# A change to a kernel

A Trainium2 kernel in raw Bass. Each change is traced through the code before it is run; then its result is given, and at the end why.

## The inputs

From the reference program:

~~~python
kernel_name = 'mk_recurrent_d2_jaxref_r8_3c6b36'
~~~

The reference program's inputs, by name, type and shape:

~~~text
L0_attn_x: float32 [4, 512, 256]
L0_attn_W_q: float32 [256, 256]
L0_attn_W_kv: float32 [256, 256]
L0_attn_W_o: float32 [256, 256]
L0_ffn_router_w: float32 [64, 256]
L0_ffn_w_gate: float32 [64, 256, 96]
L0_ffn_w_up: float32 [64, 256, 96]
L0_ffn_w_down: float32 [64, 96, 256]
L1_attn_norm_w: float32 [256]
L1_attn_wq: float32 [2048, 256]
L1_attn_wk: float32 [2048, 256]
L1_attn_wv: float32 [2048, 256]
L1_attn_wo: float32 [256, 2048]
L1_attn_qA: float32 [16, 256]
L1_attn_qB: float32 [2048, 16]
L1_attn_kA: float32 [16, 256]
L1_attn_kB: float32 [2048, 16]
L1_attn_vA: float32 [16, 256]
L1_attn_vB: float32 [2048, 16]
L1_attn_oA: float32 [16, 2048]
L1_attn_oB: float32 [256, 16]
L1_ffn_gate_w: float32 [16, 256]
L1_ffn_sgate_w: float32 [1, 256]
L1_ffn_w13: float32 [16, 352, 256]
L1_ffn_w2: float32 [16, 256, 176]
L1_ffn_shared_gate_up_w: float32 [1408, 256]
L1_ffn_shared_down_w: float32 [256, 704]
~~~

## The kernel

This version passes the check below. Parts that the changes do not touch are left out, as marked.

~~~python
from contextlib import ExitStack
import concourse.bass as bass
import numpy as np
from concourse import mybir
F32 = mybir.dt.float32
BF16 = mybir.dt.bfloat16
U32 = mybir.dt.uint32
I32 = mybir.dt.int32
ALU = mybir.AluOpType
ACT = mybir.ActivationFunctionType
AX = mybir.AxisListType
P = 128
T = 2048
NB, SEQ, D = 4, 512, 256
NT = T // P
TPB = SEQ // P
DC = D // P
# ... lines 18 to 21 left out
SLOTS = E0 * CAP
FULL = 8192
H1, DH, RANK, WIN = 16, 128, 16, 64
GH = 4
NG = H1 // GH
# ... lines 27 to 34 stand in the diff
def constants():
    s = np.arange(P)
    c = {}
    c["ident"] = np.eye(P)
    c["tri"] = (s[:, None] <= s[None, :])
    c["tri_strict"] = (s[:, None] < s[None, :])
    c["iota"] = np.tile(s[None, :], (P, 1))
    c["pid"] = s[:, None]
    c["tile_id"] = np.tile(np.arange(NT)[None, :], (P, 1))
    n = np.arange(HD0)
    f = np.zeros((HD0, HD0))
    f[:, 0] = 0.25
    f[:, 8] = 0.25 * (-1.0) ** n
    for k in range(1, 8):
        f[:, k] = np.sqrt(2 / HD0) * np.cos(2 * np.pi * k * n / HD0)
        f[:, 8 + k] = np.sqrt(2 / HD0) * np.sin(2 * np.pi * k * n / HD0)
    back = f / 4 / np.sqrt(2)
    back[:, 0], back[:, 8] = f[:, 0] / 4, f[:, 8] / 4
    c["fwd"] = np.kron(np.eye(H0), f)
    c["back"] = np.kron(np.eye(H0), back)
    theta = (1.0 / 10000.0 ** (np.arange(DH // 2, dtype=np.float32) / np.float32(DH // 2))).astype(np.float32)
    ang = (np.arange(SEQ, dtype=np.float32)[None, :] * theta[:, None]).astype(np.float64)
    c["cos"] = np.concatenate([np.cos(ang), np.cos(ang)], 0)
    c["sin"] = np.concatenate([-np.sin(ang), np.sin(ang)], 0)
    q, k = s[:, None], np.arange(KW)[None, :] - WIN
    seen = (k <= q) & (k >= q - WIN + 1)
    c["mask_first"] = np.where(seen & (k >= 0), 0.0, -1e30)
    c["mask"] = np.where(seen, 0.0, -1e30)
    return {name: np.ascontiguousarray(a, dtype=np.float32) for name, a in c.items()}
def build(nc, io, dbg):
    ctx = ExitStack()
    with ctx:
        def sb(name, shape, dt=F32):
            return ctx.enter_context(nc.sbuf_tensor(name, shape, dt))
        def sem(name):
            return ctx.enter_context(nc.semaphore(name))
        def dram(name, shape, dt=F32):
            return nc.dram_tensor(name, shape, dt, kind="ExternalOutput" if name in dbg else "Internal").ap()
        xn_d = dram("xn_d", (T, D))
        y0_d = dram("y0_d", (SLOTS, D))
        wqk_d = dram("wqk_d", (NG, P, 2, DC, 512))
        xn2_d = dram("xn2_d", (T, D))
        y1_d = dram("y1_d", (XSLOTS, D))
        hT_d = dram("hT_d", (NT, P, DC, P))
        xT_d = dram("xT_d", (NT, P, DC, P))
# ... lines 80 to 88 left out
        x_sb = sb("x_sb", [P, NT, D])
        s_sb = sb("s_sb", [P, NT, D])
# ... lines 91 to 107 left out
        w4 = sb("w4", [P, NT, K1])
        gate1 = sb("gate1", [P, NT])
# ... lines 110 to 112 left out
        arena = sb("arena", [P, ARENA])
# ... lines 114 to 116 left out
            def take(self, parts, *shape, dt=F32):
                n = int(np.prod(shape))
                words = n if dt in (F32, U32, I32) else (n + 1) // 2
                a = arena[0:parts, self.at:self.at + words]
                self.at += words
                assert self.at <= ARENA, self.at
                if dt is not F32:
                    a = a.bitcast(dt)
                if len(shape) == 2:
                    a = a.rearrange("p (a b) -> p a b", a=shape[0])
                if len(shape) == 3:
                    a = a.rearrange("p (a b c) -> p a b c", a=shape[0], b=shape[1])
                if len(shape) == 4:
                    a = a.rearrange("p (a b c d) -> p a b c d", a=shape[0], b=shape[1], c=shape[2])
                return a
        ps = [ctx.enter_context(nc.psum_tensor(f"ps{k}", [P, 512], F32)) for k in range(8)]
        turn = {e: sem(f"turn_{e}") for e in ("pe", "act", "dve", "pool", "sp")}
        stage = sem("stage")
        STAGES = [0]
        def rest(eng, name):
            eng.sem_inc(turn[name], 1)
# ... lines 138 to 140 left out
        CR = 2
        def done(eng, s, t, per=1, cr=CR):
            eng.wait_ge(s, (t + 1 + cr) * per)
        def free(eng, s, t, per=1, cr=CR):
            eng.wait_ge(s, (t + 1) * per)
        AHEAD = 4
        LORA_ORDER = (2, 0, 1)
        def upto(eng, s, k):
            eng.wait_ge(s, k + 1 + AHEAD)
        names = {}
        def loop_sem(name, by, per=1, cr=CR):
            s = sem(name)
            names.setdefault(by, []).append((s, per * cr))
            return s
        class Landed:
            def __init__(self, name, n=1, buffers=2):
                self.s = [loop_sem(f"{name}{u}", "sp", 16 * n, 1) for u in range(buffers)]
                self.n, self.buffers = n, buffers
            def done(self, eng, t, u):
                eng.wait_ge(self.s[u], 16 * self.n // self.buffers * (t - u) + 32 * self.n)
            def free(self, eng, t, u):
                eng.wait_ge(self.s[u], 16 * self.n // self.buffers * (t - u) + 16 * self.n)
        consts_in, w0_in, wvo_in, wqk_in, lora_in, w0_mm = (
            sem(n) for n in ("consts_in", "w0_in", "wvo_in", "wqk_in", "lora_in", "w0_mm"))
        lora_mm, lora_add, lora_scaled, wqk_out = (sem(n) for n in ("lora_mm", "lora_add", "lora_scaled", "wqk_out"))
        x_in = sem("x_in")
        var_ready, std_ready, stats_ready = sem("var_ready"), sem("std_ready"), sem("stats_ready")
# ... lines 168 to 176 left out
        nrm_sq = sem("nrm_sq")
        chosen0, counted0, exp0_in, exp0_done, table0_in, table0_mm = (
            sem(n) for n in ("chosen0", "counted0", "exp0_in", "exp0_done", "table0_in", "table0_mm"))
# ... lines 180 to 188 left out
        xg_in = [sem(f"xg_in{u}") for u in range(4)]
# ... lines 190 to 199 left out
        yg_in = [sem(f"yg_in{u}") for u in range(2)]
        zeroed = sem("zeroed")
# ... lines 202 to 205 left out
        ohhi_ready, tab_tiles = sem("ohhi_ready"), sem("tab_tiles")
        xn2_ready = loop_sem("xn2_ready", "act")
        xn2_kept = loop_sem("xn2_kept", "dve")
        xn2_out = Landed("xn2_out")
        tr5_ps = loop_sem("tr5_ps", "pe")
        tr5_rd = loop_sem("tr5_rd", "act")
        tr5_out = Landed("tr5_out", 2)
        lg5_ps = loop_sem("lg5_ps", "pe")
        lg5_rd = loop_sem("lg5_rd", "dve")
        chosen, counted, ranked, exp5_in, exp5_done, table_in, table_mm = (
            sem(n) for n in ("chosen", "counted", "ranked", "exp5_in", "exp5_done", "table_in", "table_mm"))
        tabs_in = sem("tabs_in")
        h_in = Landed("h_in", 2)
# ... lines 219 to 236 left out
        w13_in = sem("w13_in")
        ic7_ready = loop_sem("ic7_ready", "pool", 1, AHEAD)
        xs_in = [sem(f"xs_in{u}") for u in range(4)]
# ... lines 240 to 242 left out
        sg1_ready = loop_sem("sg1_ready", "act", 1, AHEAD)
        h1_ready = loop_sem("h1_ready", "dve", 1, AHEAD)
        h1T_ps = loop_sem("h1T_ps", "pe", 1, AHEAD)
        h1T_rd = loop_sem("h1T_rd", "act", 1, AHEAD)
        y1_ps = loop_sem("y1_ps", "pe", 1, AHEAD)
# ... lines 248 to 261 stand in the diff
        g1_ready = loop_sem("g1_ready", "act")
        fin_ready = loop_sem("fin_ready", "dve")
        out_done = Landed("out_done")
        NC0 = NT * K0
        R1 = Region()
# ... lines 267 to 295 left out
        R1.at = at_ohe
        tab_rhs = R1.take(P, NC0, 2 * PAIRS, dt=BF16)
        R1.at = at_prod
        ohlo = R1.take(P, NC0, P, dt=BF16)
        R1.at = at_prod
        assert R1.at <= at_ohhi
        R1.at = at_ohhi
        mk0 = R1.take(P, NT, E0, dt=BF16)
        R1.at = at_prod
        ohs = [R1.take(P, NT, K0 // 2, E0, dt=BF16), R1.take(P, NT, K0 // 4, E0, dt=BF16)]
        R1.at = at_s2
# ... lines 307 to 310 left out
        R1.at = at_ohe
# ... lines 312 to 332 left out
        R5.at = at_end_w
# ... lines 334 to 339 left out
        lg5 = R5.take(P, 2, E1 + 1)
        mx5 = R5.take(P, 2, 8)
        mi5 = R5.take(P, 2, 8, dt=U32)
        lgA = R5.take(P, NT, E1 + 1)
        mxA = R5.take(P, NT, K1)
        idA = R5.take(P, NT, K1)
        end_of_4 = R5.at
        R5.at = 0
        exA = R5.take(P, NT, E1)
        zA = R5.take(P, NT)
        sgA = R5.take(P, NT)
        ohA = R5.take(P, NT, K1, E1, dt=BF16)
        mkA = R5.take(P, NT, E1, dt=BF16)
        cnt = [R5.take(P, NT, E1) for _ in range(3)]
        rank = R5.take(P, NT, E1)
        ntl_i = R5.take(P, E1, dt=I32)
        ntl = [R5.take(P, E1) for _ in range(3)]
        prodA = R5.take(P, NT, K1, E1)
        dstA = R5.take(P, NT * K1)
        tileA = R5.take(P, NT * K1)
        dstI = R5.take(P, NT * K1, dt=I32)
        loA = R5.take(P, NT * K1, dt=I32)
        hiA = R5.take(P, NT * K1, dt=I32)
        ohhiA = R5.take(P, NT * K1, XT, dt=BF16)
        tab5 = R5.take(P, NT * K1, 2 * XT, dt=BF16)
        tab5f = R5.take(P, XT)
        etmp = R5.take(1, XT, E1)
        etf = R5.take(1, XT)
        assert R5.at <= at_end_w
        R5.at = at_end_w + 2 * K0
        ohloA = R5.take(P, NT * K1, P, dt=BF16)
        R6 = Region()
        qk_c = R6.take(P, 2, SEQ)
        qk_s = R6.take(P, 2, SEQ)
        qr = R6.take(P, 2, SEQ)
        kr = R6.take(P, 2, WIN + SEQ)
        vv = [R6.take(P, TPB, GH * DH) for _ in range(2)]
        sm = R6.take(P, TPB, KW)
        mn = R6.take(P, TPB)
        pp = [R6.take(P, TPB, 2 * P) for _ in range(2)]
        rs = R6.take(P, TPB)
# ... lines 381 to 387 stand in the diff
        mask1 = R6.take(P, KW)
# ... lines 389 to 397 stand in the diff
        y1s = wv_flat[:, 4 * D:8 * D].rearrange("p (u d) -> p u d", u=4)
        yr = wv_flat[:, 8 * D:16 * D].rearrange("p (u k d) -> p u k d", u=2, k=K1)
        xsT = wo_flat[:, 0:4 * D].rearrange("p (u c n) -> p u c n", u=4, c=DC)
        mix1 = wo_flat[:, 4 * D:6 * D].rearrange("p (u d) -> p u d", u=2)
# ... lines 402 to 408 stand in the diff
        h1 = sb("h1", [P, 2, F1])
        block = ctx.enter_context(nc.Block())
        NPAIR = NB * NG // 2
        def by_pairs(eng, body):
# ... lines 413 to 418 stand in the diff
                with eng.Fori(0, GT // 2) as i:
                    for u in range(2):
                        t = GT * g + 2 * i + u
                        if g < NT // GT:
# ... lines 423 to 429 left out
        def over_tiles(eng, body):
            body(0, 0, first=True)
            with eng.Fori(0, NT // 2 - 1) as i:
                body(2 * i + 1, 1)
                body(2 * i + 2, 0)
            body(NT - 1, 1, last=True)
        def flat(a):
            return a.rearrange("p a b -> p (a b)")
        def row(a):
            return a.rearrange("p a b -> p (a b)")
        def credit(eng, name):
            for s, n in names.get(name, []):
                eng.sem_inc(s, n)
        def pipelined(front, back, eng):
            front(0, 0)
            with eng.Fori(0, NT // 2 - 1) as i:
# ... lines 446 to 453 left out
        def _(sp):
            credit(sp, "sp")
            sp.dma_start(x_sb[:, :, :], io["x"].rearrange("(n p) d -> p n d", p=P)).then_inc(x_in, 16)
            for k, name in enumerate(("wq0", "wkv0", "wo0T")):
                sp.dma_start(w0_raw[:, k], io[name].rearrange("(c p) n -> p c n", p=P)).then_inc(w0_in, 16)
            sp.dma_start(fwd, io["fwd"].rearrange("(c p) n -> p c n", p=P)).then_inc(w0_in, 16)
            sp.dma_start(back, io["back"].rearrange("(c p) n -> p c n", p=P)).then_inc(w0_in, 16)
            for t, name in ((ident, "ident"), (tri, "tri"), (iota, "iota"), (pid, "pid"), (tile_id, "tile_id"), (norm_w, "norm_w")):
                sp.dma_start(t[:, :], io[name]).then_inc(consts_in, 16)
            sp.dma_start(rtT[:, :, :], io["rtT"].rearrange("(c p) n -> p c n", p=P)).then_inc(consts_in, 16)
            sp.dma_start(gtT[:, :, :], io["gtT"].rearrange("(c p) n -> p c n", p=P)).then_inc(consts_in, 16)
            sp.dma_start(wv_sb[:, :, :], io["wvT"].rearrange("(c p) n -> p c n", p=P)).then_inc(wvo_in, 16)
            sp.dma_start(wo_sb[:, :, :], io["woT"].rearrange("(h p) n -> p h n", p=P)).then_inc(wvo_in, 16)
# ... lines 467 to 475 left out
            def load_experts(j, u):
                upto(sp, y0_ps, j - 4)
                for g, name in ((0, "w_gate"), (1, "w_up")):
                    sp.dma_start(wgu_e[:, u, 4 * g:4 * g + 4, :],
                                 io[name][bass.ds(2 * j, 2)].rearrange("e (c p) f -> p (e c) f", p=P)).then_inc(we_in.s[u], 16)
                sp.dma_start(wd_e[:, u], io["w_down"][bass.ds(2 * j, 2)].rearrange("e f d -> f e d")).then_inc(we_in.s[u], 16)
# ... lines 482 to 487 left out
            with sp.Fori(0, PAIRS // 4 - 1) as i:
# ... lines 489 to 491 left out
            for k in range(4):
                if k == 0:
                    load_experts(PAIRS - 1, 3)
                    sp.dma_start(lora_oa, io["oA"]).then_inc(lora_in, 16)
                    sp.dma_start(lora_ob, io["oBT"]).then_inc(lora_in, 16)
                    for j, (an, bn) in ((2, ("vA", "vBT")), (0, ("qA", "qBT")), (1, ("kA", "kBT"))):
                        sp.dma_start(lora_a[:, j], io[an]).then_inc(lora_in, 16)
                        sp.dma_start(lora_b[:, j], io[bn]).then_inc(lora_in, 16)
                    for j, wn in enumerate(("wqT", "wkT")):
                        sp.dma_start(wqk_raw[:, j], io[wn].rearrange("(c p) n -> p c n", p=P)).then_inc(wqk_in, 16)
                store_outputs(PAIRS - 4 + k, k)
            for u in range(4):
                y0_out.done(sp, PAIRS - 4 + u, u)
            stage_end(sp, 3)
            for dst, name in ((cos, "cos"), (sin, "sin"), (mask0, "mask_first"), (mask1, "mask")):
                sp.dma_start(dst, io[name]).then_inc(tabs_in, 16)
            with sp.Fori(0, NT // 2) as i:
                for u in range(2):
                    t = 2 * i + u
                    done(sp, xn2_ready, t)
                    sp.dma_start(xn2_d[bass.ds(t * P, P), :], xn2[:, u]).then_inc(xn2_out.s[u], 16)
                    done(sp, tr5_rd, t)
                    sp.dma_start(hT_d[bass.ds(t, 1)].rearrange("a p c n -> p (a c) n"), tr5[:, u, 0]).then_inc(tr5_out.s[u], 16)
                    sp.dma_start(xT_d[bass.ds(t, 1)].rearrange("a p c n -> p (a c) n"), tr5[:, u, 1]).then_inc(tr5_out.s[u], 16)
            for u in range(2):
                xn2_out.done(sp, NT - 2 + u, u)
                tr5_out.done(sp, NT - 2 + u, u)
            def load_group(n, g, b, gg):
                sp.dma_start(wqk[gg], wqk_d[bass.ds(g, 1)].rearrange("a p s c n -> p (a s) c n")).then_inc(h_in.s[gg], 16)
                sp.dma_start(hT[gg], hT_d[bass.ds(b * TPB, TPB)].rearrange("n p c t -> p n c t")).then_inc(h_in.s[gg], 16)
            sp.wait_ge(wqk_out, 16 * 8)
# ... lines 523 to 528 stand in the diff
                    load_group(2 * i + gg, 2 * (i % 2) + gg, i // 2, gg)
            stage_end(sp, 5)
# ... lines 531 to 541 stand in the diff
                    upto(sp, y1_rd, j)
                    sp.dma_start(y1_d[bass.ds(j * P, P), :], y1s[:, u]).then_inc(y1_out.s[u], 16)
            for u in range(4):
                y1_out.done(sp, XT - 4 + u, u)
            sp.sem_inc(y1_kept, 1)
# ... lines 547 to 560 stand in the diff
        def _(pe):
            credit(pe, "pe")
            pe.wait_ge(consts_in, 16 * 8)
            pe.wait_ge(w0_in, 80)
            for m in range(DC):
# ... lines 566 to 574 left out
            def front(t, u):
                done(pe, xn_ready, t)
                free(pe, xnT_rd, t)
# ... lines 578 to 580 left out
            def back_(t, u):
                done(pe, xnT_rd, t)
                free(pe, lg_rd, t)
                for c in range(DC):
                    pe.matmul(ps[4 + u][:, 0:E0], xnT[:, u, c], rtT[:, c, :], start=(c == 0), stop=(c == DC - 1))
                free(pe, qkv_rd, t)
# ... lines 587 to 591 left out
            def running_sum(b, tt):
                t = TPB * b + tt
# ... lines 594 to 596 left out
                for j in range(tt):
                    pe.matmul(out, ones[:, :], row(qkv[:, bass.ds(TPB * b + j, 1), D:2 * D]), start=(j == 0), stop=False)
                pe.matmul(out, tri[:, :], row(qkv[:, bass.ds(t, 1), D:2 * D]), start=(tt == 0), stop=True).then_inc(cum_ps, 1)
            def spectral(b, last_batch):
                for tt in range(TPB):
                    t, u = TPB * b + tt, tt % 2
# ... lines 603 to 704 left out
            pe.matmul(ps[5][:, 0:NT * E1], ones_bf[:, :], flat(mkA), start=True, stop=True).then_inc(counted, 1)
# ... lines 706 to 745 left out
            def attend(h, n, gg, hh):
# ... lines 747 to 749 left out
                for q in range(TPB):
# ... lines 751 to 759 left out
            def output(n, g, gg, valued):
                upto(pe, ot_rd, n * GH + GH - 1)
                upto(pe, v_rd, (n + valued) * TPB + TPB - 1)
# ... lines 763 to 770 left out
            h_in.done(pe, 0, 0)
            project(0, 0, 0)
            for q in range(TPB):
                values(0, 0, 0, q)
            project(1, 0, 1)
            upto(pe, v_rd, TPB - 1)
            scores(0, 0)
            def pair(i, last_pair):
                for k in range(2 * GH):
# ... lines 780 to 787 left out
                    elif not last_pair:
                        values(n + 1, 2 * ((i + 1) % 2), 0, hh)
                    attend(h, n, gg, hh)
                    if hh == GH - 1:
# ... lines 792 to 797 stand in the diff
            def rows_in(i, j, u):
                pe.wait_ge(xs_in[u], 16 * (i + 1))
                upto(pe, xsT_rd, j - 2)
                for c in range(DC):
                    last = pe.transpose(ps[u % 2][:, c * P:(c + 1) * P], xs[:, u, c * P:(c + 1) * P], ident[:, :])
                last.then_inc(xsT_ps, 1)
            def up_proj(e, lhs, bank):
                for c in range(DC):
                    last = pe.matmul(ps[bank][:, 0:2 * F1], lhs[:, c], w13[:, c, bass.ds(e, 1), :].rearrange("p a f -> p (a f)"),
                                     start=(c == 0), stop=(c == DC - 1))
                return last
            def turn_h(u):
                pe.transpose(ps[4 + u][:, 0:P], h1[:, u, 0:P], ident[:, :])
                return pe.transpose(ps[4 + u][0:F1 - P, P:2 * P], h1[:, u, P:F1], ident[:, :])
            def down_proj(e, u, bank, start, stop):
                pe.matmul(ps[bank][:, 0:D], h1T[:, u, 0:P], w2a[:, bass.ds(e, 1), :].rearrange("p a d -> p (a d)"),
                          start=start, stop=False)
                return pe.matmul(ps[bank][:, 0:D], h1T[0:F1 - P, u, P:2 * P],
                                 w2b[:, bass.ds(e, 1), :].rearrange("p a d -> p (a d)"), start=False, stop=stop)
            def routed_up(e, j, u):
                upto(pe, xsT_rd, j)
                upto(pe, h1_ready, j - 2)
                up_proj(e, xsT[:, u], 2 + u % 2).then_inc(gu1_ps, 1)
            def routed(i, k, last_tiles):
# ... lines 822 to 826 left out
                upto(pe, h1_ready, j)
                upto(pe, h1T_rd, j - 2)
                turn_h(k % 2).then_inc(h1T_ps, 1)
                if not (last_tiles and k == 3):
                    routed_up(e, j + 1, (k + 1) % 4)
                e = expert_of(j)
                upto(pe, h1T_rd, j)
                upto(pe, y1_rd, j - 2)
                down_proj(e, k % 2, 6 + k % 2, True, True).then_inc(y1_ps, 1)
# ... lines 836 to 875 stand in the diff
            act.wait_ge(var_ready, 1)
            nc.scalar.activation(tmpa, var, ACT.Sqrt).then_inc(std_ready, 1)
            stage_end(act, 0)
            def normed(t, u):
                free(act, xnT_ps, t)
                xn_stored.free(act, t, u)
                nc.scalar.activation(xn[:, u], row(x_sb[:, bass.ds(t, 1), :]), ACT.Identity,
                                     bias=nmr[:, bass.ds(t, 1)], scale=rstd[:, bass.ds(t, 1)]).then_inc(xn_ready, 1)
            def turned(t, u):
                done(act, xnT_ps, t)
                free(act, qkv_ps, t)
                nc.scalar.activation(flat(xnT[:, u]), ps[u][:, 0:D], ACT.Copy).then_inc(xnT_rd, 1)
            def qkv_out(t, u):
                done(act, qkv_ps, t)
                nc.scalar.activation(row(qkv[:, bass.ds(t, 1), :]), ps[2 + u][:, :], ACT.Copy).then_inc(qkv_rd, 1)
# ... lines 891 to 894 left out
            with act.Fori(0, NT // 2 - 2) as i:
# ... lines 896 to 906 left out
            done(act, ss_ready, NT - 1)
# ... lines 908 to 913 left out
            def spectral(b, last_batch):
                for tt in range(TPB):
                    t, u = TPB * b + tt, tt % 2
# ... lines 917 to 922 left out
                    nc.scalar.activation(row(s_sb[:, bass.ds(t, 1), :]), ps[4 + u][:, 0:D], ACT.Copy).then_inc(s0_rd, 1)
# ... lines 924 to 938 left out
            def gate_out(j, u):
                upto(act, gu_ps, j)
                upto(act, hm_ready, j - 4)
                nc.scalar.activation(sg0[:, u], ps[2 + u % 2][0:F0, 0:P], ACT.Silu).then_inc(sg_ready, 1)
# ... lines 943 to 962 left out
            def finish(t, u):
                done(act, mix_done, t)
                nc.scalar.activation(mix[:, u], mix[:, u], ACT.Silu).then_inc(g_ready, 1)
# ... lines 966 to 983 left out
            def follow(t, u):
# ... lines 985 to 992 left out
                tr5_out.free(act, t, u)
                free(act, lg5_ps, t)
# ... lines 995 to 998 left out
            nc.scalar.activation(flat(w4[:, :, :]), flat(w4[:, :, :]), ACT.Exp)
            nc.scalar.activation(sgA, lgA[:, :, E1], ACT.Exp, scale=-1.0)
# ... lines 1001 to 1009 left out
            def value_out(n, gg, q):
                upto(act, v_ps, n * TPB + q)
                nc.scalar.activation(vv[gg][:, q], ps[2][:, :], ACT.Copy).then_inc(v_rd, 1)
            def exponentials(h, u):
# ... lines 1014 to 1016 left out
                for q in range(TPB):
# ... lines 1018 to 1021 left out
            for q in range(TPB):
# ... lines 1023 to 1030 left out
                    if not (last_pair and k == 2 * GH - 1):
                        exponentials(h + 1, (k + 1) % 2)
                    if not (last_pair and gg):
                        value_out(n + 1, 1 - gg, hh)
            by_pairs(act, pair)
# ... lines 1036 to 1041 stand in the diff
                nc.scalar.activation(flat(xsT[:, u]), ps[u % 2][:, 0:D], ACT.Copy).then_inc(xsT_rd, 1)
            def gate_out(s_in, s_free, s_out, j, u):
                upto(act, s_in, j)
                upto(act, s_free, j - 2)
                nc.scalar.activation(sg1[:, u], ps[2 + u][:, 0:F1], ACT.Silu).then_inc(s_out, 1)
            def h_out(s_in, s_free, s_out, j, u):
                upto(act, s_in, j)
                upto(act, s_free, j - 2)
                nc.scalar.activation(h1T[:, u, 0:P], ps[4 + u][:, 0:P], ACT.Copy)
                nc.scalar.activation(h1T[0:F1 - P, u, P:2 * P], ps[4 + u][0:F1 - P, P:2 * P], ACT.Copy)
                act.drain().then_inc(s_out, 1)
            def routed(i, k, last_tiles):
# ... lines 1054 to 1056 left out
                h_out(h1T_ps, y1_ps, h1T_rd, j, k % 2)
                if not (last_tiles and k == 3):
                    gate_out(gu1_ps, h1_ready, sg1_ready, j + 1, (k + 1) % 2)
            rows_out(0, 0)
            rows_out(1, 1)
            gate_out(gu1_ps, h1_ready, sg1_ready, 0, 0)
            with act.Fori(0, XT // 4 - 1) as i:
                for k in range(4):
# ... lines 1065 to 1091 stand in the diff
            credit(dve, "dve")
            nc.vector.memset(ones[:, :], 1.0)
            nc.vector.memset(ones_bf[:, :], 1.0)
            dve.wait_ge(w0_mm, 1)
            for m in range(DC):
# ... lines 1097 to 1102 left out
            def statistics(at, times):
                dve.drain()
                nc.vector.tensor_tensor(tmpa[:, at], stat6[:, at, 1], stat6[:, at, 4], ALU.subtract)
                nc.vector.tensor_tensor(nmr[:, at], stat6[:, at, 1], stat6[:, at, 4], ALU.add)
                nc.vector.tensor_tensor(var[:, at], stat6[:, at, 2], stat6[:, at, 5], ALU.add)
                dve.drain()
                nc.vector.tensor_tensor(tmpa[:, at], tmpa[:, at], tmpa[:, at], ALU.mult)
                nc.vector.tensor_scalar(var[:, at], var[:, at], 1.0 / D, LN_EPS, ALU.mult, ALU.add)
                dve.drain()
                nc.vector.scalar_tensor_tensor(var[:, at], tmpa[:, at], 0.25, var[:, at], ALU.mult, ALU.add).then_inc(var_ready, 1)
# ... lines 1113 to 1115 left out
                nc.vector.scalar_tensor_tensor(nmr[:, at], nmr[:, at], -0.5, rstd[:, at], ALU.mult, ALU.mult)
            with dve.Fori(0, NT) as t:
                nc.vector.bn_stats(row(stat6[:, bass.ds(t, 1), :]), row(x_sb[:, bass.ds(t, 1), :]))
            statistics(slice(0, NT), 1)
            stage_end(dve, 0)
            def front(t, u):
                done(dve, qkv_ps, t)
# ... lines 1123 to 1125 left out
                nc.vector.tensor_copy(row(lgA0[:, bass.ds(t, 1), :]), lg[:, u])
                dve.drain()
                nc.vector.max_index(mi[:, u], mx[:, u], lg[:, u])
                nc.vector.tensor_copy(row(mxA0[:, bass.ds(t, 1), :]), mx[:, u])
                dve.drain()
                nc.vector.tensor_copy(idA0[:, bass.ds(t * K0, K0)], mi[:, u])
            def back_(t, u):
                done(dve, sq_ready, t)
                nc.vector.tensor_reduce(row(ss[:, bass.ds(t, 1), :]), sq[:, u].rearrange("p (g d) -> p g d", d=HD0), AX.X, ALU.add)\
# ... lines 1135 to 1201 left out
            def h_product(j, u):
                upto(dve, sg_ready, j)
                upto(dve, y0_ps, j - 4)
                nc.vector.tensor_tensor(hm0[:, u], ps[2 + u % 2][0:F0, P:2 * P], sg0[:, u], ALU.mult).then_inc(hm_ready, 1)
# ... lines 1206 to 1229 left out
            def finish(t, u):
# ... lines 1231 to 1235 left out
                nc.vector.bn_stats(row(stat6[:, bass.ds(t, 1), :]), row(x_sb[:, bass.ds(t, 1), :])).then_inc(x1_done, 1)
            def between(g):
# ... lines 1238 to 1253 left out
                for n in range(8 * g, 8 * g + 8):
# ... lines 1255 to 1260 left out
                    nc.vector.scalar_tensor_tensor(a, ps[4 + n % 4][:, :], 1.0 / RANK, a, ALU.mult, ALU.add).then_inc(lora_add, 1)
            def follow(t, u):
                done(dve, xn2_ready, t)
                nc.vector.tensor_copy(row(s_sb[:, bass.ds(t, 1), :]), xn2[:, u]).then_inc(xn2_kept, 1)
                done(dve, lg5_ps, t)
                nc.vector.tensor_copy(lg5[:, u], ps[2 + u][:, 0:E1 + 1]).then_inc(lg5_rd, 1)
# ... lines 1267 to 1335 left out
            nc.vector.tensor_tensor(ohhiA, iota_bf[:, 0:XT].unsqueeze(1).to_broadcast([P, NT * K1, XT]),
                                    hiA.unsqueeze(2).to_broadcast([P, NT * K1, XT]), ALU.is_equal).then_inc(ohhi_ready, 1)
# ... lines 1338 to 1359 left out
            def cosine(h, s):
                upto(dve, proj_mm, 2 * h + s)
                upto(dve, rope_done, 2 * h + s - 2)
                nc.vector.tensor_tensor(qk_c[:, s], ps[s][:, :], cos, ALU.mult).then_inc(cos_rd, 1)
            def turned(h, u, s):
# ... lines 1365 to 1367 left out
                nc.vector.tensor_tensor(dst, qk_c[:, s], qk_s[:, s], ALU.add).then_inc(rope_done, 1)
            def masked(h):
# ... lines 1370 to 1372 left out
                for q in range(TPB):
                    mask = mask0 if q == 0 else mask1
                    nc.vector.tensor_tensor_reduce(out=sm[:, q], in0=ps[3 + q // 2][:, (q % 2) * KW:(q % 2 + 1) * KW], in1=mask,
                                                   scale=-SCALE, scalar=3e38, op0=ALU.add, op1=ALU.min,
# ... lines 1377 to 1394 left out
            def pair(i, last_pair):
                for k in range(2 * GH):
# ... lines 1397 to 1412 left out
                    if hh == GH - 1:
                        for half in range(2):
                            upto(dve, op_ps, 2 * n + half)
                            a = s_sb[:, bass.ds(i // 2 * TPB + 2 * half, 2), :]
                            nc.vector.tensor_tensor(a, ps[2 if half == 0 else 7][:, :].rearrange("p (a d) -> p a d", a=2), a, ALU.add)\
                                .then_inc(op_rd, 1)
# ... lines 1419 to 1424 stand in the diff
                nc.vector.tensor_tensor(h1[:, u], sg1[:, u], ps[2 + u][:, F1:2 * F1], ALU.mult).then_inc(s_out, 1)
            def routed(i, k, last_tiles):
                j = 4 * i + k
                if not (last_tiles and k == 3):
                    product(sg1_ready, h1T_ps, h1_ready, j + 1, (k + 1) % 2)
                upto(dve, y1_ps, j)
                y1_out.free(dve, j, k)
                nc.vector.tensor_copy(y1s[:, k], ps[6 + k % 2][:, 0:D]).then_inc(y1_rd, 1)
            product(sg1_ready, h1T_ps, h1_ready, 0, 0)
            with dve.Fori(0, XT // 4 - 1) as i:
                for k in range(4):
# ... lines 1436 to 1480 stand in the diff
            stage_end(pool, 0)
            with pool.Fori(0, NT // 2) as i:
                for u in range(2):
                    t = 2 * i + u
                    done(pool, qkv_rd, t)
                    free(pool, ss_ready, t)
                    a = row(qkv[:, bass.ds(t, 1), :])
                    rest(pool, "pool")
                    nc.gpsimd.tensor_tensor(sq[:, u], a, a, ALU.mult).then_inc(sq_ready, 1)
            stage_end(pool, 1)
            def normalise(t, u):
                a = row(qkv[:, bass.ds(t, 1), :]).rearrange("p (h k) -> p h k", k=HD0)
                nc.gpsimd.tensor_tensor(a, a, row(ss[:, bass.ds(t, 1), :]).unsqueeze(2).to_broadcast([P, 2 * H0, HD0]), ALU.mult)\
                    .then_inc(qkn_ready, 1)
            def products(t, u):
# ... lines 1496 to 1499 left out
                q = row(qkv[:, bass.ds(t, 1), 0:D])
                q4, c4, a4, b4, y4 = v4(q), v4(cs[:, u]), v4(pa), v4(pb), v4(yy[:, u])
                nc.gpsimd.tensor_tensor(pa, q, cs[:, u], ALU.mult)
                nc.gpsimd.tensor_tensor(b4[:, :, 0], q4[:, :, 1], c4[:, :, 0], ALU.mult)
                nc.gpsimd.tensor_tensor(b4[:, :, 1], q4[:, :, 0], c4[:, :, 1], ALU.mult)
                pool.drain()
                nc.gpsimd.tensor_tensor(y4[:, :, 0], a4[:, :, 0], a4[:, :, 1], ALU.subtract)
                nc.gpsimd.tensor_tensor(y4[:, :, 1], b4[:, :, 0], b4[:, :, 1], ALU.add)
# ... lines 1508 to 1512 left out
            with pool.Fori(0, NT // 2 - 1) as i:
# ... lines 1514 to 1519 left out
            with pool.Fori(0, PAIRS // 4) as i:
# ... lines 1521 to 1530 left out
            with pool.Fori(0, NT // 2) as i:
                for u in range(2):
# ... lines 1533 to 1535 left out
                    nc.gpsimd.tensor_copy(ic4[:, u * K0:(u + 1) * K0].rearrange("p a b -> p (a b)"),
                                          row(dest[:, bass.ds(t, 1), :])).then_inc(ic4_ready, 1)
# ... lines 1538 to 1547 left out
            def sine(h):
                for s in range(2):
                    upto(pool, swap_rd, 2 * h + s)
                    rest(pool, "pool")
                    nc.gpsimd.tensor_tensor(qk_s[:, s], qk_s[:, s], sin, ALU.mult).then_inc(sin_done, 1)
            def normalized(h, u):
# ... lines 1554 to 1556 left out
                nc.gpsimd.tensor_tensor(a, a, ri.unsqueeze(2).to_broadcast([P, TPB, KW]), ALU.mult).then_inc(pn_done, 1)
# ... lines 1558 to 1569 left out
            with pool.Fori(0, XT // 4) as i:
# ... lines 1571 to 1579 left out
            with pool.Fori(0, NT // 2) as i:
                for u in range(2):
                    t = 2 * i + u
                    free(pool, sum_done, t)
                    rest(pool, "pool")
                    nc.gpsimd.tensor_copy(ic8[:, u], row(dest1[:, bass.ds(t, 1), :])).then_inc(ic8_ready, 1)
                    done(pool, ic8_ready, t)
                    rest(pool, "pool")
                    for k in range(K1):
                        pool.indirect_dma_start(yr[:, u, k], None, y1_d, bass.IndirectOffsetOnAxis(ap=ic8[:, u, k:k + 1], axis=0)).then_inc(yr_in[u], 16)
DEBUG = ()
def kernel(**inputs):
# ... lines 1592 to 1602 stand in the diff
        "rtT": a["L0_ffn_router_w"].T, "w_gate": a["L0_ffn_w_gate"], "w_up": a["L0_ffn_w_up"], "w_down": a["L0_ffn_w_down"],
        "norm_w": a["L1_attn_norm_w"].reshape(DC, P).T,
        "wqT": a["L1_attn_wq"].T, "wkT": a["L1_attn_wk"].T, "wvT": a["L1_attn_wv"].T, "woT": a["L1_attn_wo"].T,
# ... lines 1606 to 1612 stand in the diff
    nc = bacc.Bacc("TRN2", target_bir_lowering=False, num_devices=1)
    io = {k: nc.dram_tensor(f"in_{k}", v.shape, F32, kind="ExternalInput").ap() for k, v in laid.items()}
    io["out"] = nc.dram_tensor("out", (T, D), F32, kind="ExternalOutput").ap()
    build(nc, io, DEBUG)
    r = run_bass_kernel_spmd(nc, [{f"in_{k}": v for k, v in laid.items()}], core_ids=[0])
    return r.results[0]["out"].reshape(NB, SEQ, D)
~~~

## The check

Each version is built for the chip and then run in the instruction-level simulator with its race detector on. The run must end, and the outputs must be finite and agree with the reference within bounds. A version can fail by a data race, a semaphore race, a deadlock, NaN or inf, wrong values, a read of memory that it has not written, or a refusal by the build. The simulator fills memory that was never written with NaN and refuses most reads of bytes that still belong to an earlier tile.

## Change 1, to the kernel above

~~~diff
--- before.py
+++ after.py
@@ -27,8 +27,7 @@
 SCALE = DH ** -0.5
 RMS_EPS = 1e-6
 E1, K1, F1, FS = 16, 4, 176, 704
-NS = FS // F1
-EA = E1 + NS
+FC = -(-FS // P)
 XT = T * K1 // P + E1
 XSLOTS = XT * P
 KW = P + WIN
@@ -248,14 +247,14 @@
         y1_rd = loop_sem("y1_rd", "dve", 1, AHEAD)
         y1_out = Landed("y1_out", 1, 4)
         y1_kept = sem("y1_kept")
-        xT_in = Landed("xT_in", 1, 4)
-        xT_used = loop_sem("xT_used", "pe", 1, AHEAD)
+        shared_in = sem("shared_in")
+        xb_in = [sem(f"xb_in{u}") for u in range(2)]
+        xb_used = loop_sem("xb_used", "pe", 1, AHEAD)
         gus_ps = loop_sem("gus_ps", "pe", 1, AHEAD)
         sgs_ready = loop_sem("sgs_ready", "act", 1, AHEAD)
         hs_ready = loop_sem("hs_ready", "dve", 1, AHEAD)
-        hsT_ps = loop_sem("hsT_ps", "pe", 1, AHEAD)
-        hsT_rd = loop_sem("hsT_rd", "act", 1, AHEAD)
         ys_ps = loop_sem("ys_ps", "pe", 1, AHEAD)
+        ys_rd = loop_sem("ys_rd", "dve", 1, AHEAD)
         ic8_ready = loop_sem("ic8_ready", "pool")
         yr_in = [sem(f"yr_in{u}") for u in range(2)]
         sum_done = loop_sem("sum_done", "dve")
@@ -381,7 +380,9 @@
         ri = R6.take(P, TPB)
         pT = R6.take(P, 2, 2 * KW)
         oT = [R6.take(P, GH, SEQ) for _ in range(2)]
+        R6_gap = R6.at
         R6.at = max(R6.at, end_of_4)
+        R6_tail = R6.at
         cos = R6.take(P, SEQ)
         sin = R6.take(P, SEQ)
         mask0 = R6.take(P, KW)
@@ -389,9 +390,17 @@
         wqk = [R6.take(P, 2, DC, 512) for _ in range(2)]
         hT = [R6.take(P, TPB, DC, P) for _ in range(2)]
         R7 = Region()
-        w13 = R7.take(P, DC, EA, 2 * F1)
-        w2a = R7.take(P, EA, D)
-        w2b = R7.take(F1 - P, EA, D)
+        w13 = R7.take(P, DC, E1, 2 * F1)
+        w2a = R7.take(P, E1, D)
+        R7.at = max(R7.at, R6_gap)
+        sgw = R7.take(P, DC, 2 * FS)
+        sdw = R7.take(P, FC, D)
+        xb = R7.take(P, 2, TPB, DC, P)
+        assert R7.at <= R6_tail
+        hsT = R7.take(P, FC, SEQ)
+        w2b = R7.take(F1 - P, E1, D)
+        sgs = R7.take(P, 2, SEQ)
+        sh0 = R7.take(P, TPB, D)
         wv_flat = wv_sb[:, :, :].rearrange("p c n -> p (c n)")
         wo_flat = wo_sb[:, :, :].rearrange("p h n -> p (h n)")
         xs = wv_flat[:, 0:4 * D].rearrange("p (u d) -> p u d", u=4)
@@ -402,7 +411,6 @@
         h1T = wo_flat[:, 8 * D:10 * D].rearrange("p (u n) -> p u n", u=2)
         g1 = wo_flat[:, 10 * D:12 * D].rearrange("p (u d) -> p u d", u=2)
         fin = wo_flat[:, 6 * D:8 * D].rearrange("p (u d) -> p u d", u=2)
-        xT = wo_flat[:, 12 * D:16 * D].rearrange("p (u c n) -> p u c n", u=4, c=DC)
         ic7 = sb("ic7", [P, 4], U32)
         ic8 = sb("ic8", [P, 2, K1], U32)
         sg1 = sb("sg1", [P, 2, F1])
@@ -413,6 +421,7 @@
             with eng.Fori(0, NPAIR - 1) as i:
                 body(i, False)
             body(NPAIR - 1, True)
+        RESULT_AFTER = ((None, None, 0, 1), (1, 2, 3, 4))
         GT = 4
         def by_groups(eng, begin, finish, between, follow):
             for g in range(NT // GT + 1):
@@ -523,6 +532,13 @@
             for gg in range(2):
                 load_group(gg, gg, 0, gg)
             stage_end(sp, 4)
+            def load_batch(b):
+                sp.dma_start(xb[:, b % 2], xT_d[b * TPB:(b + 1) * TPB].rearrange("n p c t -> p n c t")).then_inc(xb_in[b % 2], 16)
+            load_batch(0)
+            load_batch(1)
+            sp.dma_start(sgw, io["sguT"].rearrange("(c p) f -> p c f", p=P)).then_inc(shared_in, 16)
+            sp.dma_start(sdw[:, 0:FC - 1], io["sdT"][0:(FC - 1) * P, :].rearrange("(c p) d -> p c d", p=P)).then_inc(shared_in, 16)
+            sp.dma_start(sdw[0:FS - (FC - 1) * P, FC - 1], io["sdT"][(FC - 1) * P:FS, :]).then_inc(shared_in, 16)
             with sp.Fori(1, NPAIR) as i:
                 for gg in range(2):
                     upto(sp, proj_mm, 2 * GH * (2 * i + gg - 1) - 1)
@@ -531,11 +547,8 @@
             sp.dma_start(w13, io["w13T"].rearrange("(c p) e f -> p c e f", p=P)).then_inc(w13_in, 16)
             sp.dma_start(w2a, io["w2T"][:, 0:P, :].rearrange("e f d -> f e d")).then_inc(w13_in, 16)
             sp.dma_start(w2b, io["w2T"][:, P:F1, :].rearrange("e f d -> f e d")).then_inc(w13_in, 16)
-            def load_xT(t, u):
-                upto(sp, xT_used, t - 4)
-                sp.dma_start(xT[:, u], xT_d[bass.ds(t, 1)].rearrange("a p c n -> p (a c) n")).then_inc(xT_in.s[u], 16)
-            for t in range(3):
-                load_xT(t, t)
+            upto(sp, xb_used, 0)
+            load_batch(2)
             with sp.Fori(0, XT // 4) as i:
                 for u in range(4):
                     j = 4 * i + u
@@ -547,14 +560,13 @@
             def store_out(t, u):
                 done(sp, fin_ready, t)
                 sp.dma_start(io["out"][bass.ds(t * P, P), :], fin[:, u]).then_inc(out_done.s[u], 16)
-            with sp.Fori(0, NT // 4 - 1) as i:
-                for k in range(4):
-                    load_xT(4 * i + k + 3, (k + 3) % 4)
-                    store_out(4 * i + k, k % 2)
-            for k in range(4):
-                if k == 0:
-                    load_xT(NT - 1, 3)
-                store_out(NT - 4 + k, k % 2)
+            for t in range(TPB):
+                store_out(t, t % 2)
+            upto(sp, xb_used, 1)
+            load_batch(3)
+            with sp.Fori(TPB // 2, NT // 2) as i:
+                for u in range(2):
+                    store_out(2 * i + u, u)
             for u in range(2):
                 out_done.done(sp, NT - 2 + u, u)
         @block.tensor
@@ -792,6 +804,35 @@
                         output(n, 2 * (i % 2) + gg, gg, 0 if last_pair and gg else 1)
             by_pairs(pe, pair)
             stage_end(pe, 5)
+            def shared_up(b, c):
+                n, rows = FC * b + c, min(P, FS - c * P)
+                upto(pe, hs_ready, n - 2)
+                for g in range(2):
+                    for d in range(DC):
+                        last = pe.matmul(ps[2 * (c % 2) + g][0:rows, :], sgw[:, d, g * FS + c * P:g * FS + c * P + rows],
+                                         xb[:, bass.ds(b % 2, 1), :, d, :].rearrange("p a n t -> p (a n) t"),
+                                         start=(d == 0), stop=(d == DC - 1))
+                last.then_inc(gus_ps, 1)
+            def shared_down(b, k, after_routed):
+                t = TPB * b + k
+                upto(pe, hs_ready, FC * b + FC - 1)
+                upto(pe, ys_rd, t - TPB)
+                if after_routed:
+                    upto(pe, y1_rd, XT - 1)
+                for c in range(FC):
+                    rows = min(P, FS - c * P)
+                    last = pe.matmul(ps[4 + k][:, 0:D], hsT[0:rows, c, k * P:(k + 1) * P], sdw[0:rows, c], start=(c == 0), stop=(c == FC - 1))
+                last.then_inc(ys_ps, 1)
+            def shared(b, after_routed):
+                for c in range(FC):
+                    shared_up(b, c)
+                for k in range(TPB):
+                    shared_down(b, k, after_routed)
+                    if k == 0:
+                        pe.sem_inc(xb_used, 1)
+            pe.wait_ge(shared_in, 48)
+            pe.wait_ge(xb_in[0], 16)
+            shared(0, False)
             pe.wait_ge(w13_in, 48)
             def expert_of(j):
                 return pe.value_load(etab[0:1, bass.ds(j, 1)], min_val=0, max_val=E1 - 1)
@@ -836,40 +877,15 @@
             rows_in(0, 0, 0)
             rows_in(0, 1, 1)
             routed_up(expert_of(0), 0, 0)
+            upto(pe, ys_rd, TPB - 1)
             with pe.Fori(0, XT // 4 - 1) as i:
                 for k in range(4):
                     routed(i, k, False)
             for k in range(4):
                 routed(XT // 4 - 1, k, True)
-            def shared_up(t, q, u):
-                n = NS * t + q
-                if q == 0:
-                    xT_in.done(pe, t, u)
-                upto(pe, hs_ready, n - 4)
-                up_proj(E1 + q, xT[:, u], q).then_inc(gus_ps, 1)
-            def shared(t, u, last_tile):
-                for q in range(NS):
-                    n = NS * t + q
-                    upto(pe, hs_ready, n)
-                    upto(pe, hsT_rd, n - 2)
-                    turn_h(q % 2).then_inc(hsT_ps, 1)
-                    if q == NS - 1:
-                        pe.sem_inc(xT_used, 1)
-                    if not (last_tile and q >= NS - 2):
-                        shared_up(t + (q + 2) // NS, (q + 2) % NS, (u + (q + 2) // NS) % 4)
-                    if q == 0:
-                        free(pe, sum_done, t)
-                    upto(pe, hsT_rd, n)
-                    down_proj(E1 + q, q % 2, 6 + u % 2, q == 0, q == NS - 1).then_inc(ys_ps, 1)
-            upto(pe, h1T_rd, XT - 1)
-            shared_up(0, 0, 0)
-            shared_up(0, 1, 0)
-            upto(pe, y1_rd, XT - 1)
-            with pe.Fori(0, NT // 4 - 1) as i:
-                for k in range(4):
-                    shared(4 * i + k, k, False)
-            for k in range(4):
-                shared(NT - 4 + k, k, k == 3)
+            for b in range(1, NB):
+                pe.wait_ge(xb_in[b % 2], 16 * (b // 2 + 1))
+                shared(b, True)
         @block.scalar
         def _(act):
             credit(act, "act")
@@ -1036,6 +1052,13 @@
             stage_end(act, 5)
             def evacuate(dst, src):
                 nc.scalar.activation(dst, src, ACT.Copy)
+            def shared_gate(b, c):
+                n, rows = FC * b + c, min(P, FS - c * P)
+                upto(act, gus_ps, n)
+                upto(act, hs_ready, n - 2)
+                nc.scalar.activation(sgs[0:rows, c % 2], ps[2 * (c % 2)][0:rows, :], ACT.Silu).then_inc(sgs_ready, 1)
+            for c in range(FC):
+                shared_gate(0, c)
             def rows_out(j, u):
                 upto(act, xsT_ps, j)
                 upto(act, gu1_ps, j - 4)
@@ -1065,27 +1088,19 @@
                     routed(i, k, False)
             for k in range(4):
                 routed(XT // 4 - 1, k, True)
-            def shared_gate(n, q):
-                upto(act, gus_ps, n)
-                upto(act, hs_ready, n - 2)
-                nc.scalar.activation(sg1[:, q % 2], ps[q][:, 0:F1], ACT.Silu).then_inc(sgs_ready, 1)
             def out_gate(t, u):
                 done(act, sum_done, t)
                 free(act, fin_ready, t)
                 nc.scalar.activation(g1[:, u], mix1[:, u], ACT.Silu).then_inc(g1_ready, 1)
-            def shared(t, u, first=False, last=False):
-                for q in range(NS):
-                    n = NS * t + q
-                    h_out(hsT_ps, ys_ps, hsT_rd, n, q % 2)
-                    if not (last and q >= NS - 2):
-                        shared_gate(n + 2, (q + 2) % NS)
-                    if q == 2 and not first:
-                        out_gate(t - 1, 1 - u)
-            upto(act, h1_ready, XT - 1)
-            shared_gate(0, 0)
-            shared_gate(1, 1)
-            upto(act, y1_ps, XT - 1)
-            over_tiles(act, shared)
+            for b in range(1, NB):
+                for c in range(FC):
+                    shared_gate(b, c)
+                    for k in range(TPB):
+                        if RESULT_AFTER[b == 1][k] is not None and c == RESULT_AFTER[b == 1][k] + 1:
+                            out_gate(TPB * (b - 1) + k, k % 2)
+                out_gate(TPB * b, 0)
+                out_gate(TPB * b + 1, 1)
+            out_gate(NT - 2, 0)
             out_gate(NT - 1, 1)
         @block.vector
         def _(dve):
@@ -1419,6 +1434,16 @@
                             dve.drain()
             by_pairs(dve, pair)
             stage_end(dve, 5)
+            def shared_product(b, c):
+                n, rows = FC * b + c, min(P, FS - c * P)
+                upto(dve, sgs_ready, n)
+                upto(dve, ys_ps, TPB * b - 1)
+                nc.vector.tensor_tensor(hsT[0:rows, c], sgs[0:rows, c % 2], ps[2 * (c % 2) + 1][0:rows, :], ALU.mult).then_inc(hs_ready, 1)
+            for c in range(FC):
+                shared_product(0, c)
+            for k in range(TPB):
+                upto(dve, ys_ps, k)
+                nc.vector.tensor_copy(sh0[:, k], ps[4 + k][:, 0:D]).then_inc(ys_rd, 1)
             def product(s_in, s_free, s_out, j, u):
                 upto(dve, s_in, j)
                 upto(dve, s_free, j - 2)
@@ -1436,45 +1461,45 @@
                     routed(i, k, False)
             for k in range(4):
                 routed(XT // 4 - 1, k, True)
-            def shared_product(n, q):
-                upto(dve, sgs_ready, n)
-                upto(dve, hsT_ps, n - 2)
-                nc.vector.tensor_tensor(h1[:, q % 2], sg1[:, q % 2], ps[q][:, F1:2 * F1], ALU.mult).then_inc(hs_ready, 1)
-            def add_routed(t, u, k):
+            def sum_up(t, k):
+                u = k % 2
+                dve.wait_ge(yr_in[u], 16 * K1 // 2 * (t - u) + 16 * K1)
+                free(dve, g1_ready, t)
+                if t < TPB:
+                    nc.vector.tensor_scalar(mix1[:, u], sh0[:, k], gate1[:, t:t + 1], None, ALU.mult)
+                else:
+                    upto(dve, ys_ps, t)
+                    nc.vector.tensor_scalar(mix1[:, u], ps[4 + k][:, 0:D], gate1[:, t:t + 1], None, ALU.mult).then_inc(ys_rd, 1)
+                for j in range(K1):
+                    dve.drain()
+                    last = nc.vector.scalar_tensor_tensor(mix1[:, u], yr[:, u, j], w4[:, t, j:j + 1], mix1[:, u], ALU.mult, ALU.add)
+                last.then_inc(sum_done, 1)
+            def result(t, k):
+                u = k % 2
+                done(dve, g1_ready, t)
+                out_done.free(dve, t, u)
+                nc.vector.tensor_tensor(g1[:, u], g1[:, u], s_sb[:, t], ALU.mult)
                 dve.drain()
-                return nc.vector.scalar_tensor_tensor(mix1[:, u], yr[:, u, k],
-                                                      w4[:, bass.ds(t, 1), k:k + 1].rearrange("p a b -> p (a b)"), mix1[:, u],
-                                                      ALU.mult, ALU.add)
-            def sum_up(t, u, part):
-                if part == 0:
-                    upto(dve, ys_ps, NS * t + NS - 1)
-                    dve.wait_ge(yr_in[u], 16 * K1 // 2 * (t - u) + 16 * K1)
-                    free(dve, g1_ready, t)
-                    nc.vector.tensor_scalar(mix1[:, u], ps[6 + u][:, 0:D], gate1[:, bass.ds(t, 1)], None, ALU.mult)
-                    add_routed(t, u, 0)
-                elif part == 1:
-                    add_routed(t, u, 1)
-                    add_routed(t, u, 2)
-                elif part == 2:
-                    add_routed(t, u, 3).then_inc(sum_done, 1)
-                else:
-                    done(dve, g1_ready, t)
-                    out_done.free(dve, t, u)
-                    nc.vector.tensor_tensor(g1[:, u], g1[:, u], row(s_sb[:, bass.ds(t, 1), :]), ALU.mult)
-                    dve.drain()
-                    nc.vector.tensor_tensor(fin[:, u], row(x_sb[:, bass.ds(t, 1), :]), g1[:, u], ALU.add).then_inc(fin_ready, 1)
-            def shared(t, u, first=False, last=False):
-                for q in range(NS):
-                    if not (last and q >= NS - 2):
-                        shared_product(NS * t + q + 2, (q + 2) % NS)
-                    if not first:
-                        sum_up(t - 1, 1 - u, q)
-            upto(dve, h1T_ps, XT - 1)
-            shared_product(0, 0)
-            shared_product(1, 1)
-            over_tiles(dve, shared)
-            for part in range(4):
-                sum_up(NT - 1, 1, part)
+                nc.vector.tensor_tensor(fin[:, u], x_sb[:, t], g1[:, u], ALU.add).then_inc(fin_ready, 1)
+            for b in range(1, NB):
+                t0 = TPB * (b - 1)
+                for c in range(FC):
+                    shared_product(b, c)
+                    for k in range(TPB):
+                        if c == RESULT_AFTER[b == 1][k]:
+                            if t0 + k:
+                                result(t0 + k - 1, (k - 1) % TPB)
+                            sum_up(t0 + k, k)
+                    if c == RESULT_AFTER[b == 1][TPB - 1] + 1:
+                        result(t0 + TPB - 1, TPB - 1)
+                sum_up(TPB * b, 0)
+                result(TPB * b, 0)
+                sum_up(TPB * b + 1, 1)
+            result(NT - 3, 1)
+            sum_up(NT - 2, 2)
+            sum_up(NT - 1, 3)
+            result(NT - 2, 2)
+            result(NT - 1, 3)
         @block.gpsimd
         def _(pool):
             credit(pool, "pool")
@@ -1592,11 +1617,6 @@
     import concourse.bacc as bacc
     from concourse.bass_utils import run_bass_kernel_spmd
     a = {k: np.ascontiguousarray(v) for k, v in inputs.items()}
-    E, I2, I = E1, 2 * F1, F1
-    gu = a["L1_ffn_shared_gate_up_w"]
-    shared = gu.reshape(2, NS, F1, D).transpose(1, 0, 2, 3).reshape(NS, 2 * F1, D)
-    w13 = np.concatenate([a["L1_ffn_w13"], shared], 0)
-    w2 = np.concatenate([a["L1_ffn_w2"].transpose(0, 2, 1), a["L1_ffn_shared_down_w"].T.reshape(NS, F1, D)], 0)
     laid = {
         "x": a["L0_attn_x"].reshape(T, D),
         "wq0": a["L0_attn_W_q"], "wkv0": a["L0_attn_W_kv"], "wo0T": a["L0_attn_W_o"].T,
@@ -1606,7 +1626,8 @@
         "qA": a["L1_attn_qA"], "kA": a["L1_attn_kA"], "vA": a["L1_attn_vA"], "oA": a["L1_attn_oA"],
         "qBT": a["L1_attn_qB"].T, "kBT": a["L1_attn_kB"].T, "vBT": a["L1_attn_vB"].T, "oBT": a["L1_attn_oB"].T,
         "gtT": np.concatenate([a["L1_ffn_gate_w"], a["L1_ffn_sgate_w"]], 0).T,
-        "w13T": w13.transpose(2, 0, 1), "w2T": w2,
+        "w13T": a["L1_ffn_w13"].transpose(2, 0, 1), "w2T": a["L1_ffn_w2"].transpose(0, 2, 1),
+        "sguT": a["L1_ffn_shared_gate_up_w"].T, "sdT": a["L1_ffn_shared_down_w"].T,
     }
     laid.update(constants())
     laid = {k: np.ascontiguousarray(v) for k, v in laid.items()}
~~~

### Trace

1. The hunks in order.
- Constants: `NS`, `EA` go, `FC = 6` comes.
- Semaphores: `xT_in`, `xT_used`, `hsT_ps`, `hsT_rd` go; `shared_in`, `xb_in[2]`, `xb_used`, `ys_rd` come.
- R6: marks `R6_gap` and `R6_tail`.
- R7: `w13`, `w2a`, then `sgw`, `sdw`, `xb` in the gap, then `hsT`, `w2b`, `sgs`, `sh0`. `xT` is removed.
- `RESULT_AFTER` table.
- SP: loads of `xb`, `sgw`, `sdw` during stage 5; batches 2 and 3 later; new store order.
- PE: `shared_up` on banks 0-3, `shared_down` on banks 4-7; batch 0 before the routed tiles.
- ACT: `shared_gate` into `sgs`, new `out_gate` order.
- DVE: `shared_product` into `hsT`, copies into `sh0`, new `sum_up` and `result`.
- Host: `sguT`, `sdT`, `w13T` without shared rows.

2. Arena placement. R6 in words: 3 x 1024 + 1152 + 4096 + 768 + 4 + 2048 + 4 + 4 + 768 + 4096 = 16012 = `R6_gap`. R7: `w13` 2 x 16 x 352 = 11264 and `w2a` 4096 give 15360, lifted to 16012. `sgw` 2816, `sdw` 1536, `xb` 2048 end at 22412. `assert R7.at <= R6_tail` needs `end_of_4` of at least 22412. The lines that set `at_end_w` are left out, so the assert cannot be closed. The rest of R7 adds 3072 + 4096 + 1024 + 1024 and ends at 31628. R6 ends at `R6_tail` + 7552, so at least 29964 if the assert holds. `ARENA` is also left out. This stays a remaining risk.

3. Do the early loads hit live bytes? `xb`, `sgw`, `sdw` lie in 16012..22412, between R6's work buffers and its tail, so stage 5 does not touch them. Stage 4 buffers may lie there; the loads follow `stage_end(sp, 4)`. Its body is left out, but the w13 load over R6 depends on the same kind of barrier at stage 5. `xT_d` is complete because `tr5_out.done` for both buffers precedes it. `hsT`, `w2b`, `sgs`, `sh0` overlap cos, `wqk`, `hT`, and are first written after stage 5.

4. Does each load land before its read, and is each slot free? PE waits `shared_in` 48, the total of three DMAs, and `xb_in[0]` 16. Batch 1 waits `xb_in[1]` 16, batches 2 and 3 wait 32. Slot 0 is reloaded after `upto(sp, xb_used, 0)`, value 5 with credit 4; slot 1 after value 6. The `sem_inc` is a sequencer instruction and could pass a running matmul, as the Trainium skill's PSUM page warns. Yet `shared_down` for k = 0 has already waited `hs_ready` of 6b + 5, and each product follows its gate, which follows `gus_ps`. All reads of `xb` are complete by then.

5. Shapes. The moving operand is [128, 4, 128], 512 columns, one bank. Stationary `sgw[:, d, ...]` is [128, rows], rows 128 five times and then 704 - 640 = 64. Down: `hsT[0:rows, c, 128 columns]` against `sdw[0:rows, c]` [rows, 256]. The last chunk loads 64 rows of `sdw` and reads 64; partitions 64..127 of chunk 5 stay unread in both `sdw` and `hsT`. On the host, gate rows 0..703 and up rows 704..1407 match `g * FS`, and the old reshape also put gate first.

6. Banks 0-3 in shared work. Chunk n writes banks 2(c%2) and +1 after `hs_ready` n-2; FC is even, so parity holds between batches. That product ran after its gate, so both readers are done. ACT on bank 0 or 2 and DVE on bank 1 or 3 never share a bank. `sgs[c % 2]` is freed by the same semaphore. `start=(d == 0)` opens one group per bank, so no second group clears its bits.

7. Transition to routed. `rows_in(0, 0, 0)` writes bank 0, last read for chunk 4; `hs_ready` 5 was waited. Routed uses banks 4-7, and `upto(pe, ys_rd, TPB - 1)` before the loop means the four `sh0` copies are done. The earlier `routed_up` uses bank 2 only.

8. Transition back. `shared_up(1, 0)` waits only old counts. Bank 0 and 1 transposes were evacuated: `routed_up` of tile 79 waited `xsT_rd` 79. Banks 2 and 3: the turn of tile 79 waited `h1_ready` 79, after the gate and product read them. Banks 4-7 in down wait `upto(pe, y1_rd, XT - 1)`, which follows `y1_ps` and therefore `h1T_rd`. No reader remains.

9. `hsT` reuse: product of batch b waits `ys_ps` 4b-1; b = 0 gives a wait for 4, the credit. Bank 4+k reuse waits `ys_rd` t-4: tiles 0-3 count by copy, later tiles by the `tensor_scalar`. Sixteen increments in all, with none doubled for t < 4.

10. DVE order, b = 1: sum 0 after c = 1; result 0, sum 1 after c = 2; result 1, sum 2; result 2, sum 3 at c = 4; result 3 at c = 5; then sum 4, result 4, sum 5. Middle b = 2: result 5, sum 6; result 6, sum 7; result 7; sum 8, result 8, sum 9. b = 3 ends at sum 13; the tail does result 13, sums 14 and 15, results 14 and 15. Every tile comes once.

11. Could ACT and DVE block each other? ACT b = 1 gates tile 0 after c = 2, tile 3 after c = 5, then 4 and 5. Result 0 at c = 2 needs out_gate 0, which needs sum 0 from c = 1. Product 9 needs gate c = 3, behind out_gate 0, already satisfied. Product 12 sits behind out_gate 5, whose sum precedes it. Sum 15 waits `g1_ready` 16 = credit 2 + 14, reached at out_gate 13. out_gate 15 waits `fin_ready` 16, reached at result 13, before it in DVE order. No cycle appears.

12. PE against DVE: product 12 waits `ys_ps` 7, and of `ys_rd` down of batch 1 needs only the copies. Product 18 waits `ys_ps` 11, needing `ys_rd` 7, given by sum 7 in b = 2. SP stores 0-3, then waits `xb_used` 1, which PE gives in batch 1 after `hs_ready` 11; nothing there needs batch 3. `Fori(2, 8)` covers tiles 4-15.

13. Same-engine hazards. `sh0` is written by DVE and read much later by DVE; the copy's `ys_rd` reaches PE, and PE's `y1_ps` is waited by DVE, so the order is complete. Inside `sum_up`, `dve.drain()` stands before each accumulate, and in `result` before `fin`. `mix1[u]` reuse waits `free(dve, g1_ready, t)`. `yr_in[u]` waits 32(t-u)+64: tile 2 needs 128, two tiles of 64. `fin` for tile 4 waits 48 = credit 16 plus two stores.

14. Weighing. No race, deadlock or wrong index follows from the printed lines. What stays open is the space assert, which would be a build refusal. The riskiest new access is the stage 5 load of `xb`, `sgw` and `sdw` into the gap, closed by `assert R7.at <= R6_tail` and `stage_end(sp, 4)`. The forecast is a pass.

Verdict before the run: it passes the check (chance of passing: 84 in 100).

### Result

The version passed the check.

## Why change 1 passed

A near version failed with a data race:

~~~text
RaceCondition: Single-core race (core 0)
WRITE(arena) without proper synchronization with prior op READ(arena) which is PE instruction #2765, but this WRITE is only synchronized with PE instructions through #2758. The current op is SDMA packets on HWDGE queue of SP (qSPDynamicHW) engines 0,1,2,3,4,5,6,7,8,9,10,11,12,13,14,15 (#262 on engine 0).
Prior Instruction I-2428 :  PE Matmult out=[dt.float32@ps3_set:[[512, 64], [1, 512]]] in=[dt.float32@arena_set+20364:[[32512, 128], [256, 4], [1, 128]], dt.float32@arena_set+17356:[[32512, 128], [1, 64]]] start_tensor_calc=True stop_tensor_calc=False tile_size=(128, 64) tile_position=(0, 0) 
[cut]
~~~

From that version to this one:

~~~diff
--- before.py
+++ after.py
@@ -561,7 +561,9 @@
                 done(sp, fin_ready, t)
                 sp.dma_start(io["out"][bass.ds(t * P, P), :], fin[:, u]).then_inc(out_done.s[u], 16)
+            for t in range(TPB):
+                store_out(t, t % 2)
             upto(sp, xb_used, 1)
             load_batch(3)
-            with sp.Fori(0, NT // 2) as i:
+            with sp.Fori(TPB // 2, NT // 2) as i:
                 for u in range(2):
                     store_out(2 * i + u, u)
@@ -825,7 +827,8 @@
                 for c in range(FC):
                     shared_up(b, c)
-                pe.sem_inc(xb_used, 1)
                 for k in range(TPB):
                     shared_down(b, k, after_routed)
+                    if k == 0:
+                        pe.sem_inc(xb_used, 1)
             pe.wait_ge(shared_in, 48)
             pe.wait_ge(xb_in[0], 16)
@@ -1094,5 +1097,5 @@
                     shared_gate(b, c)
                     for k in range(TPB):
-                        if c == RESULT_AFTER[b == 1][k]:
+                        if RESULT_AFTER[b == 1][k] is not None and c == RESULT_AFTER[b == 1][k] + 1:
                             out_gate(TPB * (b - 1) + k, k % 2)
                 out_gate(TPB * b, 0)
@@ -1488,5 +1491,5 @@
                                 result(t0 + k - 1, (k - 1) % TPB)
                             sum_up(t0 + k, k)
-                    if c == RESULT_AFTER[b == 1][TPB - 1] + (1 if b > 1 else 0):
+                    if c == RESULT_AFTER[b == 1][TPB - 1] + 1:
                         result(t0 + TPB - 1, TPB - 1)
                 sum_up(TPB * b, 0)
~~~

The weakest place is the release of an `xb` slot. `pe.sem_inc(xb_used, 1)` hangs on no matmul, and the Trainium skill's PSUM page says a sequencer instruction waits only for dispatch. Here it follows `shared_down(b, 0, ...)`, which waits `upto(pe, hs_ready, FC * b + FC - 1)`. That product follows `sgs_ready`, hence `gus_ps` of chunk 5, so all reads of `xb` are complete.

The near version incremented straight after the `shared_up` calls. Its message fits: 16012 + 2816 + 1536 = 20364 is slot 0 of `xb`, and 17356 - 16012 = 1344 = `FS` + 640 is the up half of chunk 5, written to ps3. The SP write is very likely `load_batch(2)`, ordered with PE only through #2758 while the read is #2765.

The later increment needs the stores moved too. It now depends on product 11, which follows `result(2, 2)`, and that waits in `out_done.free` for store 0. With `upto(sp, xb_used, 1)` ahead of all stores this would be a cycle (not run); storing tiles 0-3 first avoids it. The old increment needed only `hs_ready` 9, ahead of result 2.

On a chip. No chip run of this version is shown, and a pass in the simulator leaves that open.

The trace in hindsight. The forecast was right. Step 4 decided it: it names the sequencer increment and closes it with the `hs_ready` wait of 6b + 5. Step 12 is thin: it notes that stores 0-3 precede the `xb_used` wait, but not that result 2 needs store 0 before product 11 can issue. Steps 2 and 3 rested on left-out lines: `ARENA`, `at_end_w` and the body of `stage_end`. The pass settles the assert and the fit. The message's row step of 32512 words shows 31628 fits, with 884 to spare. For step 3 the pass settles only that the simulator saw no conflict.

To carry over. When a buffer is released by a bare `sem_inc` on PE, find an earlier PE wait that implies the last reading matmul completed, or an explicit PE drain after that matmul. If the increment moves behind such a wait, trace whether the consumer now holds back work which that wait needs.
